# A change to a kernel

A Trainium2 kernel in raw Bass. Each change is traced through the code before it is run; then its result is given, and at the end why.

## The inputs

From the reference program:

~~~python
kernel_name = 'mk_xattn_ffn_d1_seqx_r2_4f4bd9'
~~~

The reference program's inputs, by name, type and shape:

~~~text
x: float32 [8, 512, 2048]
ctx_4096: float32 [8, 512, 2048]
L0_ffn_A_w: float32 [512, 2048]
L0_ffn_B_w: float32 [2048, 512]
L0_ffn_Wq_w: float32 [16, 2048]
L0_ffn_keys: float32 [64, 16]
~~~

## The kernel

This version passes the check below. Parts that the changes do not touch are left out, as marked.

~~~python
from contextlib import ExitStack
import numpy as np
import concourse.bass as bass
from concourse import mybir
F32 = mybir.dt.float32
F32R = mybir.dt.float32r
ALU = mybir.AluOpType
ACT = mybir.ActivationFunctionType
B, L, D = 8, 512, 2048
P = 128
CH = 512
GPB = D // CH
GROUPS = B * GPB
LT = L // P
CT = CH // P
TOPK = 12
NEG = -3.0e38
EPS = 1e-5
NFFN, EXPERTS, RANK, RDIM, TOPE = 512, 64, 8, 16, 16
SCALING = 2.0
TOKENS = B * L
TT = TOKENS // P
KD = D // P
KN = NFFN // P
RING = 4
ROWS = np.concatenate([np.arange(P), 255 - np.arange(P), 511 - np.arange(P), 256 + np.arange(P)])
LAST_ROW = 2 * P
def transform_tables():
    H = L // 2
    p = np.arange(P)
    cos, sin, pi = np.cos, np.sin, np.pi
    def alt(n):
        return 1.0 - 2.0 * (n % 2)
# ... lines 34 to 104 left out
    def cat(ms):
        return np.ascontiguousarray(np.concatenate(ms, 1).astype(np.float32))
# ... lines 107 to 110 left out
def build_program(nc, x, ctx, a_w, b_w, wq_w, keys, tables, out):
    with ExitStack() as st:
        place = [st]
        def sb(name, shape, dt=F32):
            return place[0].enter_context(nc.sbuf_tensor(name, shape, dt))
        def ps(name, shape):
            return place[0].enter_context(nc.psum_tensor(name, shape, F32))
        def sem(name):
            return st.enter_context(nc.semaphore(name))
        ident, pace = sb("ident", [P, P]), sb("pace", [P, 32])
        bn_x, norm_x = sb("bn_x", [P, LT, GPB, 6]), [sb(f"norm_x{n}", [P, LT, 2]) for n in range(2)]
        rstd2, shift2 = sb("rstd2", [P, TT]), sb("shift2", [P, TT])
# ... lines 123 to 143 left out
        rows = [sb(f"rows{n}", [P, D]) for n in range(RING)]
        xin = sb("xin", [P, D // 2])
        a_hi, a_lo = sb("a_hi", [P, KD, NFFN], F32R), sb("a_lo", [P, KD, NFFN], F32R)
        xt, xn = sb("xt", [P, 2, KD, P], F32R), sb("xn", [P, D])
# ... lines 148 to 171 left out
        even_copied, att_done, stored = sem("even_copied"), sem("att_done"), sem("stored")
        rows_loaded = [sem(f"rows_loaded{n}") for n in range(RING)]
        small_loaded, xin_loaded, out_stored = sem("small_loaded"), sem("xin_loaded"), sem("out_stored")
        part_hi, part_lo = sem("part_hi"), sem("part_lo")
        x2_added, stat2_step, root2_done, norm2_ready = (
            sem("x2_added"), sem("stat2_step"), sem("root2_done"), sem("norm2_ready"))
        xn_ready, tp_ready, tp_hi, tp_lo = sem("xn_ready"), sem("tp_ready"), sem("tp_hi"), sem("tp_lo")
# ... lines 179 to 188 left out
        out_rows = out.rearrange("b l d -> (b l) d").rearrange("(t p) d -> t p d", p=P)
        def quarter(r, off):
            return (3 + r + off) % GPB, (3 + r + off) // GPB
        def at_group(arr, k, r, off):
            q, later = quarter(r, off)
            return arr[bass.ds(k + later, 1), :, :, q * CH:(q + 1) * CH].rearrange("o p j c -> (o p) j c")
        def is_step(i, n):
            return isinstance(i, int) and i == n
        def evac_cyc(i, n):
            return n if is_step(i, 0) else 12 * i - 4 + n
        def evac_neg(i, n):
            return 4 + n if is_step(i, 0) else 12 * i + n
        def evac_wt(i, n):
            return 12 * i + 4 + n - (8 if is_step(i, GROUPS) else 0)
        def pair_x(i, n):
            return n if is_step(i, 0) else 8 * i - 6 + n
        def pair_w(i, n):
            return 8 * i - 4 + n - (2 if is_step(i, GROUPS) else 0)
        def pair_out(i, n):
            return 8 * i + n - (2 if is_step(i, GROUPS) else 0)
        def prod_x(i, n):
            return n if is_step(i, 0) else 6 * i - 4 + n
        def prod_w(i, n):
            return 6 * i - 2 + n - (2 if is_step(i, GROUPS) else 0)
        def corr_at(i, t, second):
            return 8 * i + 4 * (t // 2) + 2 * second + t % 2 + 1
        def topk_at(i, t, stage):
            return 24 * i + 12 * (t // 2) + 2 * stage + t % 2 + 1
        def exp_at(i, t, small):
            return 8 * i + 4 * (t // 2) + 2 * small + t % 2 + 1
        W_BLOCKS = (2, 3, 0, 1)
        SPLITS = 2
        NORM_OPS = 5
        def steps(eng, body):
            for r in (1, 2, 3):
                body(-1, r, True, r > 1, True, True)
            with eng.Fori(0, B - 2) as k:
                for r in range(4):
                    body(k, r, True, True, True, True)
            for r in range(4):
                body(B - 2, r, True, True, True, False)
            body(B - 1, 0, True, True, False, False)
            body(B - 1, 1, False, True, False, False)
        PARTS = 8
        def part_slot(n):
            return 2 + n % 2
        def part_count(n):
            return 16 * (n // 2 + 1)
        def part_of(n, a, b):
            if n < 4:
                return a[:, 4 * n:4 * n + 4, :].rearrange("p m c -> p (m c)")
            return b[:, n - 4, :, :].rearrange("p m c -> p (m c)")
        def tile_count(k, j):
            return 16 * (k + j // RING + 1 + (PARTS // 2 if j % RING >= 2 else 0))
        def tp_at(t, q):
            return 4 * t + q
        def out_at(t, q):
            return 4 * t + q
        def later_tile(u):
            return not (isinstance(u, int) and u + 2 >= TT)
        def each_tile(eng, body):
            body(-1, -1, 2, False, False, True)
            body(0, -1, 3, True, False, True)
            for r in range(RING):
                body(1 + r, 0, r, True, True, True)
            with eng.Fori(1, TT // RING - 1) as k:
                for r in range(RING):
                    body(RING * k + 1 + r, k, r, True, True, True)
            for r in range(RING):
                u = TT - RING + 1 + r
                body(u, TT // RING - 1, r, u < TT, True, u + 1 < TT)
        block = st.enter_context(nc.Block())
        @block.sync
        def _(sp):
            def load_x(k, r, off):
                sp.dma_start(xf[:], at_group(x_t, k, r, off)).then_inc(x_loaded, 16)
            def load_v(k, r, off):
                sp.dma_start(vf[:], at_group(ctx_t, k, r, off)).then_inc(v_loaded, 16)
            def load_last(k, r, off):
                q, later = quarter(r, off)
                row = ctx[bass.ds(k + later, 1), LAST_ROW:LAST_ROW + 1, q * CH:(q + 1) * CH].rearrange("o p c -> (o p) c")
                sp.dma_start(v_last[:], row.broadcast_to((P, CH))).then_inc(last_loaded, 16)
            def load_stat(k, r, dst, signal):
                sp.dma_start(dst, x_t[bass.ds(k + 2, 1), :, :, r * CH:(r + 1) * CH]
                             .rearrange("o p j c -> (o p) j c")).then_inc(signal, 16)
# ... lines 274 to 285 left out
            def body(k, r, a, b, f, s):
                i = 4 * k + 3 + r
                def next_stat():
                    sp.wait_ge(stat_used, LT * (i + 2))
                    load_stat(k, r, stat_in[:], stat_loaded)
# ... lines 291 to 306 left out
                if b:
                    sp.wait_ge(att_done, i)
                    sp.dma_start(at_group(att_t, k, r, -1), att_sb[:]).then_inc(stored, 16)
            def load_part(n):
                if n >= 2:
                    sp.wait_ge(part_hi, n - 1)
                    sp.wait_ge(part_lo, n - 1)
                slot = part_slot(n)
                sp.dma_start(rows[slot][:], a_w[n] if n < 4 else b_w[n - 4]).then_inc(rows_loaded[slot], 16)
            def load_xin(t, h):
                if not (is_step(t, 0) and h == 0):
                    sp.wait_ge(x2_added, 2 * t + h)
                sp.dma_start(xin[:], x_rows[bass.ds(t, 1), :, h * (D // 2):(h + 1) * (D // 2)]
                             .rearrange("o p d -> (o p) d")).then_inc(xin_loaded, 16)
            def first_tiles(i):
                sp.wait_ge(evac_ready, evac_neg(i, 3) + 1)
                sp.wait_ge(stat_used, LT * (i - 2))
                sp.wait_ge(stored, 16 * GPB)
                for t in range(2):
                    sp.dma_start(rows[t][:], out_rows[t]).then_inc(rows_loaded[t], 16)
                for n in range(2):
                    load_part(n)
                sp.wait_ge(prod_ready, prod_w(i, 3) + 1)
                sp.wait_ge(dc_put, i)
                for h in range(2):
                    load_xin(0, h)
            def first_parts(i):
                load_part(2)
                sp.wait_ge(prod_ready, prod_w(i, 3) + 1)
                sp.dma_start(wq[:].rearrange("p m r -> p (m r)"), wq_w).then_inc(small_loaded, 16)
                sp.dma_start(keys4[:], keys).then_inc(small_loaded, 16)
                load_xin(1, 0)
                load_part(3)
                load_part(4)
                load_xin(1, 1)
            steps(sp, body)
            for n in range(5, PARTS):
                load_part(n)
            sp.wait_ge(stored, 16 * GROUPS)
            for t in (2, 3):
                sp.wait_ge(part_hi, PARTS - 3 + t)
                sp.wait_ge(part_lo, PARTS - 3 + t)
                sp.dma_start(rows[t][:], out_rows[t]).then_inc(rows_loaded[t], 16)
            def tile_step(u, k, r, a, b, f):
                if later_tile(u) and not is_step(u, -1):
                    for h in range(2):
                        load_xin(u + 2, h)
                if b:
                    sp.wait_ge(out_taken, out_at(u - 1, 3) + 1)
                    sp.dma_start(out_rows[bass.ds(u - 1, 1)].rearrange("o p d -> (o p) d"), rows[r][:]).then_inc(out_stored, 16)
                if b and not (isinstance(u, int) and u + 3 >= TT):
                    sp.wait_ge(out_stored, 16 * u)
                    sp.dma_start(rows[r][:], out_rows[bass.ds(u + 3, 1)].rearrange("o p d -> (o p) d")).then_inc(rows_loaded[r], 16)
            each_tile(sp, tile_step)
            sp.wait_ge(out_stored, 16 * TT)
        @block.tensor
        def _(pe):
            def split_mm(out, lhs_hi, lhs_lo, rhs_hi, rhs_lo, start, stop):
                nc.tensor.matmul(out, lhs_hi, rhs_hi, start=start, stop=False)
                nc.tensor.matmul(out, lhs_hi, rhs_lo, start=False, stop=False)
                return nc.tensor.matmul(out, lhs_lo, rhs_hi, start=False, stop=stop)
            pe.wait_ge(fwd_loaded, 16)
            def body(k, r, a, b, f, s):
# ... lines 370 to 386 left out
                def x_spectrum(n):
# ... lines 388 to 391 left out
                    elif not is_step(i, 0):
                        if n == 0:
                            pe.wait_ge(even_copied, i - 1)
                        else:
                            pe.wait_ge(att_done, i - 1)
                    for part, (t, fold) in enumerate(((4, 0), (1, 3)) if n == 0 else ((2, 2), (3, 1))):
                        last = nc.tensor.matmul(pair_ps[:, 2 * n + part, :], fwd[:, t, :], xf[:, fold, :], start=True, stop=True)
                    last.then_inc(pair_ready, 1)
                def ctx_negacyclic():
                    for n in range(4):
                        if n < 3:
                            pe.wait_ge(evac_act, 6 * i + 3 + n)
                        else:
                            pe.wait_ge(evac_dve, 2 * i + 1)
                        t = 5 + 4 * (n // 2) + 2 * (n % 2)
                        first, second = (3, 1) if n % 2 == 0 else (0, 2)
                        nc.tensor.matmul(evac_ps[n % 2][:], fwd[:, t, :], vf[:, first, :], start=True, stop=False)
                        nc.tensor.matmul(evac_ps[n % 2][:], fwd[:, t + 1, :], vf[:, second, :], start=False, stop=True).then_inc(evac_ready, 1)
# ... lines 410 to 442 left out
                def weights_spectrum(n):
# ... lines 444 to 450 left out
                    else:
                        pe.wait_ge(att_done, i - 1)
                    if is_step(i, 1) and n == 0:
                        pe.wait_ge(tables_split, SPLITS)
# ... lines 455 to 462 left out
                    last.then_inc(pair_ready, 1)
                def out_rows(part, row, start, stop):
                    rows = ((0, 2, 5, 7), (1, 3, 4, 6))[part]
                    for h in range(2):
                        last = nc.tensor.matmul(pair_ps[:, 2 * part + h, :], back[:, 8 * h + 4 * part + rows.index(row), :],
                                                r_f[:, row, :], start=start, stop=stop)
                    return last
# ... lines 470 to 484 left out
                if b:
# ... lines 486 to 495 left out
                    pe.wait_ge(add_done, prod_w(i, 3) + 1)
                    out_rows(0, 2, False, True).then_inc(pair_ready, 1)
                    out_rows(1, 1, False, False)
                    out_rows(1, 3, False, True).then_inc(pair_ready, 1)
            steps(pe, body)
            def turn_tile(t, q):
                if q == 0:
                    pe.wait_ge(xn_ready, t + 1)
                n = tp_at(t, q)
                if not (isinstance(n, int) and n < 2):
                    pe.wait_ge(tp_lo, n - 1)
                for m in range(4):
                    last = nc.tensor.transpose(tp_ps[q % 2][:, m, :], xn[:, (4 * q + m) * P:(4 * q + m + 1) * P], ident[:])
                last.then_inc(tp_ready, 1)
            def tile_step(u, k, r, a, b, f):
                if a:
                    pe.wait_ge(tp_hi, tp_at(u, 3) + 1)
                    pe.wait_ge(tp_lo, tp_at(u, 3) + 1)
                    if is_step(u, 0):
                        pe.wait_ge(small_loaded, 32)
                        pe.wait_ge(part_hi, 4)
                        pe.wait_ge(part_lo, 4)
                    else:
                        pe.wait_ge(sc_copied, u)
                    for g in range(KD // 4):
                        for j in range(4):
                            kt = 4 * g + j
                            last = nc.tensor.matmul(sc_ps[32 * j:32 * j + 32, 0:2 * P], wq[:, kt, :], xt[:, :, kt, :].bitcast(F32),
                                                    start=g == 0, stop=g == KD // 4 - 1)
                    last.then_inc(q_ready, 1)
                if b:
                    if is_step(u, 1):
                        pe.wait_ge(att_done, GROUPS)
                    pe.wait_ge(zg_ready, u)
                    for m in range(KN):
                        last = nc.tensor.transpose(zt_ps[:, m, :], zg[:, m * P:(m + 1) * P], ident[:])
                    last.then_inc(zt_ready, 1)
                if a:
                    for kt in range(KD):
                        if kt == 4:
                            pe.wait_ge(q_copied, u + 1)
                            nc.tensor.matmul(sc_ps[:, 2 * P:2 * P + EXPERTS], q_sb[:, 0, :], keys4[:], start=True, stop=False)
                            nc.tensor.matmul(sc_ps[:, 2 * P:2 * P + EXPERTS], q_sb[:, 1, :], keys4[:], start=False, stop=True).then_inc(sc_ready, 1)
                        last = split_mm(z_ps[:], xt[:, 0, kt, :], xt[:, 1, kt, :], a_hi[:, kt, :], a_lo[:, kt, :],
                                        kt == 0, kt == KD - 1)
                    last.then_inc(z_ready, 1)
                def out_bank(q):
                    if is_step(u, 1) and q == 0:
                        pe.wait_ge(part_hi, PARTS)
                        pe.wait_ge(part_lo, PARTS)
                    if not (is_step(u, 1) and q < 2):
                        pe.wait_ge(out_taken, out_at(u - 1, q) - 1)
                    for m in range(KN):
                        last = split_mm(out_ps[q % 2][:], zt_hi[:, m, :], zt_lo[:, m, :],
                                        b_hi[:, q, m, :], b_lo[:, q, m, :], m == 0, m == KN - 1)
                    last.then_inc(out_ready, 1)
                if f:
                    turn_tile(u + 1, 0)
                    turn_tile(u + 1, 1)
                if b:
                    pe.wait_ge(zt_hi_done, u)
                    pe.wait_ge(zt_lo_done, u)
                    out_bank(0)
                if f:
                    turn_tile(u + 1, 2)
                if b:
                    out_bank(1)
                if f:
                    turn_tile(u + 1, 3)
                if b:
                    out_bank(2)
                    out_bank(3)
            each_tile(pe, tile_step)
        @block.vector
        def _(dve):
            held = [0]
            def hold(sem_, value):
                dve.wait_ge(sem_, value)
                nc.vector.memset(pace[:, held[0] % 32:held[0] % 32 + 1], 0.0)
                held[0] += 1
            def statistics(src, q, n, tiles=range(LT)):
                for j in tiles:
                    op = nc.vector.bn_stats(bn_x[:, j, q, :], src[:, j, :])
                    if n is not None:
                        op.then_inc(stat_used, 1)
            def means(m):
                mv, y = norm_x
                if not is_step(m, 0):
                    hold(norm_ready, NORM_OPS * m)
                for j in range(LT):
                    nc.vector.bn_aggr(mv[:, j, :], bn_x[:, j, :, :].rearrange("p g s -> p (g s)")).then_inc(norm_step, 1)
                dve.wait_ge(norm_step, 8 * m + 4)
                nc.vector.tensor_scalar(y[:, :, 0], mv[:, :, 1], EPS, -0.5, ALU.add, ALU.mult).then_inc(norm_step, 1)
                nc.vector.tensor_scalar(mv[:, :, 0], mv[:, :, 0], -1.0, None, ALU.mult).then_inc(norm_step, 1)
            def invert(m):
                mv, y = norm_x
                dve.wait_ge(root_done, m + 1)
                nc.vector.reciprocal(y[:, :, 1], y[:, :, 1]).then_inc(norm_step, 1)
                dve.wait_ge(norm_step, 8 * m + 7)
                nc.vector.tensor_scalar(mv[:, :, 1], y[:, :, 1], 1.5, None, ALU.mult).then_inc(norm_step, 1)
# ... lines 596 to 603 left out
            bn_x2 = bn_x[:, 0, :, :]
            def part_low(n):
                dve.wait_ge(part_hi, n + 1)
                nc.vector.tensor_tensor(part_of(n, a_lo, b_lo), rows[part_slot(n)][:],
                                        part_of(n, a_hi, b_hi).bitcast(F32), ALU.subtract).then_inc(part_lo, 1)
            def half_statistics(t, slot, h):
                dve.wait_ge(x2_added, 2 * t + h + 1)
                for q in (2 * h, 2 * h + 1):
                    nc.vector.bn_stats(bn_x2[:, q, :], rows[slot][:, q * 512:(q + 1) * 512]).then_inc(stat2_step, 1)
            def tile_mean(t):
                hold(stat2_step, 9 * t + 4)
                nc.vector.bn_aggr(mean2, bn_x2.rearrange("p g s -> p (g s)")).then_inc(stat2_step, 1)
                dve.wait_ge(stat2_step, 9 * t + 5)
                nc.vector.tensor_scalar(root2, mean2[:, 1:2], EPS, None, ALU.add).then_inc(stat2_step, 1)
            def tile_normalizer(t):
                col = bass.ds(t, 1)
                dve.wait_ge(root2_done, t + 1)
                nc.vector.reciprocal(near2, near2).then_inc(stat2_step, 1)
                dve.wait_ge(stat2_step, 9 * t + 7)
                nc.vector.tensor_tensor(root2, root2, near2, ALU.mult).then_inc(stat2_step, 1)
                dve.wait_ge(stat2_step, 9 * t + 8)
                nc.vector.scalar_tensor_tensor(root2, root2, -0.5, near2, ALU.mult, ALU.mult).then_inc(stat2_step, 1)
                dve.wait_ge(stat2_step, 9 * t + 9)
                nc.vector.scalar_tensor_tensor(rstd2[:, col], root2, 1.5, near2, ALU.add, ALU.mult).then_inc(norm2_ready, 1)
                dve.wait_ge(norm2_ready, 2 * t + 1)
                nc.vector.scalar_tensor_tensor(shift2[:, col], mean2[:, 0:1], -1.0, rstd2[:, col],
                                               ALU.mult, ALU.mult).then_inc(norm2_ready, 1)
            def body(k, r, a, b, f, s):
                i = 4 * k + 3 + r
                cur, before = (r + 1) % 2, r % 2
                def products(idx, pair, vs, plus_one):
                    c_ps, s_ps = (pair_ps[:, 2 * pair + part, :].unsqueeze(1).broadcast_to((P, 2, CH)) for part in range(2))
                    slot = prod[:, pair, :, :]
                    if not (isinstance(idx, int) and idx < 2):
                        dve.wait_ge(add_done, idx - 1)
                    if plus_one:
                        nc.vector.scalar_tensor_tensor(slot[:, 0:2, :], c_ps, 1.0, vs[:, 0:2, :], ALU.add, ALU.mult)
                    else:
                        nc.vector.tensor_tensor(slot[:, 0:2, :], c_ps, vs[:, 0:2, :], ALU.mult)
                    nc.vector.tensor_tensor(slot[:, 2:4, :], s_ps, vs[:, 1:3, :], ALU.mult).then_inc(prod_ready, 1)
                def evac_sin(n):
                    dve.wait_ge(evac_ready, evac_neg(i, 2 * n + 1) + 1)
                    if n == 0:
                        if is_step(i, 0):
                            dve.wait_ge(tables_loaded, 16 * 5)
                        dve.wait_ge(last_loaded, 16 * (i + 1))
                    nc.vector.scalar_tensor_tensor(v_neg[cur][:, 3 * n + 1, :], v_last[:], ones[:, n:n + 1], evac_ps[1][:],
                                                   ALU.mult, ALU.add).then_inc(evac_dve, 1)
                def sums_of(tiles):
                    for second in (0, 1):
                        for t in tiles:
                            even, odd = lag_ps[t % 2][:, 0:L // 2], e[:, t, L // 2:L]
                            if not second:
                                dve.wait_ge(odd_copied, CT * i + t + 1)
                                op = nc.vector.tensor_tensor(e[:, t, 0:L // 2], even, odd, ALU.add)
                            else:
                                dve.wait_ge(corr_summed, corr_at(i, t, 0))
                                op = nc.vector.tensor_tensor(odd[:, 1:], even[:, 1:], odd[:, 1:], ALU.subtract)
                            op.then_inc(corr_summed, 1)
                def topk(t, stage):
                    if stage == 0:
                        hold(corr_summed, corr_at(i, t, 1))
                        op = nc.vector.max(top[:, t, 0:8], e[:, t, :])
                    elif stage == 1:
                        dve.wait_ge(topk_step, topk_at(i, t, 0))
                        op = nc.vector.tensor_scalar(neg_max[:, t:t + 1], top[:, t, 0:1], -1.0, None, ALU.mult)
                    elif stage == 2:
                        op = nc.vector.match_replace(pick[:, t, :], top[:, t, 0:8], e[:, t, :], NEG)
                    elif stage == 3:
                        hold(topk_step, topk_at(i, t, 2))
                        op = nc.vector.max(top[:, t, 8:16], pick[:, t, :])
                    elif stage == 4:
                        dve.wait_ge(topk_step, topk_at(i, t, 3))
                        op = nc.vector.memset(top[:, t, TOPK:16], NEG)
                    else:
                        hold(topk_step, topk_at(i, t, 4))
                        op = nc.vector.match_replace(pick[:, t, :], top[:, t, 8:16], pick[:, t, :], NEG)
                    op.then_inc(topk_step, 1)
                def choose(t):
                    dve.wait_ge(exp_done, exp_at(i, t, True))
                    nc.vector.reciprocal(inv_sum[:, t:t + 1], exp_sum[:, t:t + 1]).then_inc(inv_done, 1)
                    dve.wait_ge(topk_step, topk_at(i, t, 5))
                    nc.vector.scalar_tensor_tensor(e[:, t, :], pick[:, t, :], NEG, e[:, t, :],
                                                   ALU.is_equal, ALU.mult).then_inc(picked, 1)
                def topk_stages(pair, stages):
                    for stage in stages:
                        for t in pair:
                            topk(t, stage)
                def first_statistics():
                    if not is_step(i, 0):
                        dve.wait_ge(stat_loaded, 16 * (i + 2))
                        statistics(stat_in, r, i, (0, 1))
                if a:
                    for n in range(2):
                        dve.wait_ge(pair_ready, pair_x(i, n) + 1)
# ... lines 699 to 745 left out
                if last_step:
                    part_low(1)
                    part_low(2)
                    half_statistics(0, 0, 0)
                    half_statistics(0, 0, 1)
                    tile_mean(0)
                    part_low(3)
                    tile_normalizer(0)
                if a:
                    topk_stages((0, 1), range(6))
                    for t in (0, 1):
                        choose(t)
                    sums_of((2, 3))
                    topk_stages((2, 3), range(4))
                if b:
                    dve.wait_ge(even_copied, i)
                    dve.wait_ge(pair_ready, pair_out(i, 1) + 1)
                    if not is_step(i, 1):
                        dve.wait_ge(stored, 16 * (i - 1))
                    nc.vector.tensor_tensor(att_sb[:, 0:2, :], even_sb[:], pair_ps[:, 2:4, :], ALU.add)
                    nc.vector.tensor_tensor(att_sb[:, 2:4, :], even_sb[:], pair_ps[:, 2:4, :], ALU.subtract).then_inc(att_done, 1)
                if a:
                    topk_stages((2, 3), (4, 5))
                    for t in (2, 3):
                        choose(t)
            steps(dve, body)
            dve.wait_ge(stored, 16 * GROUPS)
            def tile_step(u, k, r, a, b, f):
                if a:
                    dve.wait_ge(sc_ready, u + 1)
                    nc.vector.tensor_copy(scores[:], sc_ps[:, 2 * P:2 * P + EXPERTS]).then_inc(sc_copied, 1)
                    hold(sc_copied, u + 1)
                    nc.vector.max(best[:, 0:8], scores[:]).then_inc(route_step, 1)
                    dve.wait_ge(route_step, 5 * u + 1)
                    nc.vector.tensor_scalar(best_neg[:], best[:, 0:1], -1.0, None, ALU.mult).then_inc(route_step, 1)
                    nc.vector.match_replace(rest[:], best[:, 0:8], scores[:], NEG).then_inc(route_step, 1)
# ... lines 782 to 790 left out
                    nc.vector.reciprocal(gate_inv[:], gate_sum[:]).then_inc(gate_step, 1)
                    dve.wait_ge(gate_step, 2 * u + 1)
                    dve.wait_ge(route_step, 5 * u + 5)
                    nc.vector.tensor_scalar(gate[:], rest[:], NEG, gate_inv[:], ALU.is_equal, ALU.mult).then_inc(gate_step, 1)
                    dve.wait_ge(gate_step, 2 * u + 2)
                    nc.vector.tensor_tensor(gate[:], gate[:], score_exp[:], ALU.mult).then_inc(gate_ready, 1)
                if is_step(u, 0):
                    part_low(6)
                    part_low(7)
                if later_tile(u):
                    half_statistics(u + 2, (r + 3) % RING, 0)
                if a:
                    dve.wait_ge(gate_ready, u + 1)
                    dve.wait_ge(z_ready, u + 1)
                    if b:
                        dve.wait_ge(zt_ready, u)
                    nc.vector.tensor_tensor(zg[:].rearrange("p (e r) -> p e r", r=RANK),
                                            z_ps[:].rearrange("p (e r) -> p e r", r=RANK),
                                            gate[:].unsqueeze(2).broadcast_to((P, EXPERTS, RANK)), ALU.mult).then_inc(zg_ready, 1)
                def tile_low(q):
                    if f:
                        n = tp_at(u + 1, q)
                        dve.wait_ge(tp_hi, n + 1)
                        part = slice(4 * q, 4 * q + 4)
                        nc.vector.tensor_tensor(xt[:, 1, part, :], tp_ps[q % 2][:], xt[:, 0, part, :].bitcast(F32),
                                                ALU.subtract).then_inc(tp_lo, 1)
                def add_out(q):
                    if b:
                        cols = slice(q * 512, (q + 1) * 512)
                        dve.wait_ge(out_ready, out_at(u - 1, q) + 1)
                        nc.vector.scalar_tensor_tensor(rows[r][:, cols], out_ps[q % 2][:], SCALING, rows[r][:, cols],
                                                       ALU.mult, ALU.add).then_inc(out_taken, 1)
                tile_low(0)
                tile_low(1)
                if later_tile(u):
                    half_statistics(u + 2, (r + 3) % RING, 1)
                    tile_mean(u + 2)
                add_out(0)
                if later_tile(u):
                    tile_normalizer(u + 2)
                tile_low(2)
                add_out(1)
                tile_low(3)
                if is_step(u, -1):
                    part_low(4)
                    part_low(5)
                add_out(2)
                add_out(3)
            each_tile(dve, tile_step)
        @block.scalar
        def _(act):
            def norm(k, r, off, tiles):
                for j in tiles:
                    t = slice(j, j + 1)
                    nc.scalar.activation(xf[:, j, :], xf[:, j, :], ACT.Identity, bias=shift[:, t], scale=rstd[:, t]).then_inc(normed, 1)
            def norm_inputs(k, r, off):
                act.wait_ge(x_loaded, 16 * (4 * k + 3 + r + off) + 16)
                act.wait_ge(norm_ready, NORM_OPS * (k + quarter(r, off)[1]) + NORM_OPS)
            def root(m):
                act.wait_ge(norm_step, 8 * m + 5)
                nc.scalar.activation(norm_x[1][:, :, 1], norm_x[1][:, :, 0], ACT.Sqrt, scale=-2.0).then_inc(root_done, 1)
            def part_high(n):
                act.wait_ge(rows_loaded[part_slot(n)], part_count(n))
                nc.scalar.activation(part_of(n, a_hi, b_hi), rows[part_slot(n)][:], ACT.Copy).then_inc(part_hi, 1)
            def tile_root(t):
                act.wait_ge(stat2_step, 9 * t + 6)
                nc.scalar.activation(norm_x[1][:, 0, 1:2], norm_x[1][:, 0, 0:1], ACT.Sqrt).then_inc(root2_done, 1)
            root(0)
            norm_inputs(-1, 1, 0)
            norm(-1, 1, 0, range(LT))
            def body(k, r, a, b, f, s):
                i = 4 * k + 3 + r
                cur, before = (r + 1) % 2, r % 2
                def evac_from(bank, n, dst):
                    act.wait_ge(evac_ready, n + 1)
                    nc.scalar.activation(dst, evac_ps[bank][:], ACT.Copy).then_inc(evac_act, 1)
                def minus(dst, src, n):
                    act.wait_ge(evac_act, n)
                    nc.scalar.activation(dst, src, ACT.Copy, scale=-1.0).then_inc(minus_done, 1)
                def weigh(g, t):
                    act.wait_ge(inv_done, CT * g + t + 1)
                    act.wait_ge(picked, CT * g + t + 1)
                    nc.scalar.activation(e[:, t, :], e[:, t, :], ACT.Copy, scale=inv_sum[:, t:t + 1]).then_inc(weighted, 1)
                def odd_copies(tiles):
                    for t in tiles:
                        act.wait_ge(lag_ready, CT * i + t + 1)
                        nc.scalar.activation(e[:, t, L // 2:L], lag_ps[t % 2][:, L // 2:L], ACT.Copy).then_inc(odd_copied, 1)
                def big_exp(t):
                    act.wait_ge(topk_step, topk_at(i, t, 2))
                    nc.scalar.activation(e[:, t, :], e[:, t, :], ACT.Exp, bias=neg_max[:, t:t + 1]).then_inc(exp_done, 1)
                def top_exp(g, t):
                    act.wait_ge(topk_step, topk_at(g, t, 3))
                    nc.scalar.activation(exp_top[:, t, :], top[:, t, 0:TOPK], ACT.Exp, bias=neg_max[:, t:t + 1],
                                         accum_out=exp_sum[:, t:t + 1]).then_inc(exp_done, 1)
                if a:
                    if b and not is_step(i, 1):
                        act.wait_ge(prod_ready, prod_w(i - 1, 3) + 1)
                    for part in range(2):
                        evac_from(part, evac_cyc(i, part), v_cyc[cur][:, part, :])
                if b:
                    for t in (2, 3):
                        top_exp(i - 1, t)
                if a:
                    for part in range(2):
                        evac_from(part, evac_cyc(i, 2 + part), v_cyc[cur][:, 3 + part, :])
                    for n in range(2):
                        minus(v_cyc[cur][:, 3 * n + 2, :], v_cyc[cur][:, 3 * n, :], 6 * i + 2 * n + 1)
                if b:
                    for t in (2, 3):
                        weigh(i - 1, t)
                if a:
                    evac_from(0, evac_neg(i, 0), v_neg[cur][:, 0, :])
                    minus(v_neg[cur][:, 2, :], v_neg[cur][:, 0, :], 6 * i + 5)
                    evac_from(0, evac_neg(i, 2), v_neg[cur][:, 3, :])
# ... lines 905 to 930 left out
                if a:
                    for t in (0, 1):
                        big_exp(t)
                    for t in (0, 1):
                        top_exp(i, t)
                    odd_copies((2, 3))
                    for t in (0, 1):
                        weigh(i, t)
                if is_step(i, GROUPS):
                    part_high(2)
                    tile_root(0)
                    part_high(3)
                if b:
                    act.wait_ge(pair_ready, pair_out(i, 0) + 1)
                    if not is_step(i, 1):
                        act.wait_ge(att_done, i - 1)
                    nc.scalar.activation(even_sb[:], pair_ps[:, 0:2, :], ACT.Copy).then_inc(even_copied, 1)
                if a:
                    for t in (2, 3):
                        big_exp(t)
            steps(act, body)
            act.wait_ge(att_done, GROUPS)
            act.wait_ge(stored, 16 * GROUPS)
            def tile_step(u, k, r, a, b, f):
                if a:
                    act.wait_ge(q_ready, u + 1)
                    if b:
                        act.wait_ge(sc_ready, u)
                    nc.scalar.activation(q_sb[:].rearrange("p s t -> p (s t)"), sc_ps[:, 0:2 * P], ACT.Copy).then_inc(q_copied, 1)
                if f:
                    act.wait_ge(norm2_ready, 2 * (u + 1) + 2)
                    if a:
                        act.wait_ge(tp_ready, tp_at(u, 3) + 1)
                    t = bass.ds(u + 1, 1)
                    nc.scalar.activation(xn[:], rows[(r + 2) % RING][:], ACT.Identity, bias=shift2[:, t],
                                         scale=rstd2[:, t]).then_inc(xn_ready, 1)
                if b:
                    act.wait_ge(zt_ready, u)
                    if not is_step(u, 1):
                        act.wait_ge(out_ready, out_at(u - 2, 3) + 1)
                    nc.scalar.activation(zt_hi[:], zt_ps[:], ACT.Copy).then_inc(zt_hi_done, 1)
                if a:
                    act.wait_ge(route_step, 5 * u + 3)
                    if b:
                        act.wait_ge(gate_ready, u)
                    nc.scalar.activation(score_exp[:], scores[:], ACT.Exp, bias=best_neg[:]).then_inc(gate_exp, 1)
                    act.wait_ge(route_step, 5 * u + 4)
                    nc.scalar.activation(best_exp[:], best[:], ACT.Exp, bias=best_neg[:], accum_out=gate_sum[:]).then_inc(gate_exp, 1)
                if is_step(u, 0):
                    part_high(6)
                    part_high(7)
                if f:
                    for q in range(4):
                        if q == 0 and a:
                            act.wait_ge(z_ready, u + 1)
                        act.wait_ge(tp_ready, tp_at(u + 1, q) + 1)
                        nc.scalar.activation(xt[:, 0, 4 * q:4 * q + 4, :], tp_ps[q % 2][:], ACT.Copy).then_inc(tp_hi, 1)
                        if q == 2 and later_tile(u):
                            tile_root(u + 2)
                if is_step(u, -1):
                    part_high(4)
                    part_high(5)
            each_tile(act, tile_step)
        @block.gpsimd
        def _(pool):
            def fold_x(g):
                pool.wait_ge(normed, LT * g + LT)
                if is_step(g, 1):
                    pool.wait_ge(x_ready, 1)
                else:
                    pool.wait_ge(v_ready, max(g, 1) if isinstance(g, int) else g)
                nc.gpsimd.tensor_tensor(half_fold[:, 0:2, :], xf[:, 0:2, :], xf[:, 2:4, :], ALU.add)
                nc.gpsimd.tensor_tensor(half_fold[:, 2:4, :], xf[:, 0:2, :], xf[:, 2:4, :], ALU.subtract).then_inc(x_half, 1)
                pool.wait_ge(x_half, g + 1)
                nc.gpsimd.tensor_tensor(xf[:, 0:2, :], half_fold[:, 0:4:2, :], half_fold[:, 1:4:2, :], ALU.add)
                nc.gpsimd.tensor_tensor(xf[:, 2:4, :], half_fold[:, 0:4:2, :], half_fold[:, 1:4:2, :], ALU.subtract).then_inc(x_ready, 1)
            def fold_v(g):
                pool.wait_ge(v_loaded, 16 * g + 16)
                if not is_step(g, 0):
                    pool.wait_ge(x_ready, g + 1)
                nc.gpsimd.tensor_tensor(half_fold[:, 0:2, :], vf[:, 0:2, :], vf[:, 2:4, :], ALU.add)
                nc.gpsimd.tensor_tensor(half_fold[:, 2:4, :], vf[:, 0:2, :], vf[:, 2:4, :], ALU.subtract).then_inc(v_half, 1)
                pool.wait_ge(v_half, g + 1)
                nc.gpsimd.tensor_tensor(vf[:, 0:2, :], half_fold[:, 0:4:2, :], half_fold[:, 1:4:2, :], ALU.add)
                nc.gpsimd.tensor_tensor(vf[:, 2:4, :], half_fold[:, 0:4:2, :], half_fold[:, 1:4:2, :], ALU.subtract).then_inc(v_ready, 1)
            def add_products(idx, slot, dst):
                pool.wait_ge(prod_ready, idx + 1)
                nc.gpsimd.tensor_tensor(dst, prod[:, slot, 0:2, :], prod[:, slot, 2:4, :], ALU.add).then_inc(add_done, 1)
            def fold_w(g, t):
                pool.wait_ge(weighted, CT * g + t + 1)
                up, down = e[:, t, 1:L // 2], e[:, t, L // 2 + 1:L]
                nc.gpsimd.tensor_tensor(pick[:, t, 1:L // 2], up, down, ALU.add).then_inc(w_folded, 1)
                nc.gpsimd.tensor_tensor(pick[:, t, L // 2 + 1:L], up, down, ALU.subtract).then_inc(w_folded, 1)
                nc.gpsimd.tensor_copy(pick[:, t, 0:L:L // 2], e[:, t, L // 2::-(L // 2)]).then_inc(w_folded, 1)
# ... lines 1025 to 1038 left out
            def add_x(t, k, j):
                buf = rows[j % RING]
                pool.wait_ge(rows_loaded[j % RING], tile_count(k, j))
                for h in range(2):
                    cols = slice(h * (D // 2), (h + 1) * (D // 2))
                    pool.wait_ge(xin_loaded, 16 * (2 * t + h + 1))
                    nc.gpsimd.tensor_tensor(buf[:, cols], xin[:], buf[:, cols], ALU.add).then_inc(x2_added, 1)
# ... lines 1046 to 1076 left out
            def tile_step(u, k, r, a, b, f):
                if later_tile(u) and not is_step(u, -1):
                    add_x(u + 2, k, 3 + r)
            each_tile(pool, tile_step)
_INS = ["x", "ctx_4096", "L0_ffn_A_w", "L0_ffn_B_w", "L0_ffn_Wq_w", "L0_ffn_keys"]
# ... lines 1082 to 1095 left out
def kernel(**inputs):
# ... lines 1097 to 1102 left out
    for name in _INS:
        a = _np.ascontiguousarray(laid_out(name, _np.asarray(inputs[name])))
        arrays[f"in_{name}_dram"] = a
        args.append(nc.dram_tensor(f"in_{name}_dram", a.shape, _mybir.dt.from_np(a.dtype), kind="ExternalInput").ap())
    for name, a in transform_tables().items():
        arrays[f"table_{name}_dram"] = a
        tabs[name] = nc.dram_tensor(f"table_{name}_dram", a.shape, _mybir.dt.float32, kind="ExternalInput").ap()
    out = nc.dram_tensor("out_0_dram", (B, L, D), _mybir.dt.float32, kind="ExternalOutput").ap()
# ... lines 1111 to 1114 left out
~~~

## The check

Each version is built for the chip and then run in the instruction-level simulator with its race detector on. The run must end, and the outputs must be finite and agree with the reference within bounds. A version can fail by a data race, a semaphore race, a deadlock, NaN or inf, wrong values, a read of memory that it has not written, or a refusal by the build. The simulator fills memory that was never written with NaN and refuses most reads of bytes that still belong to an earlier tile.

## Change 1, to the kernel above

~~~diff
--- before.py
+++ after.py
@@ -347,10 +347,12 @@
                 sp.wait_ge(part_hi, PARTS - 3 + t)
                 sp.wait_ge(part_lo, PARTS - 3 + t)
                 sp.dma_start(rows[t][:], out_rows[t]).then_inc(rows_loaded[t], 16)
+            load_xin(2, 0)
             def tile_step(u, k, r, a, b, f):
                 if later_tile(u) and not is_step(u, -1):
-                    for h in range(2):
-                        load_xin(u + 2, h)
+                    load_xin(u + 2, 1)
+                if later_tile(u + 1) and not is_step(u, -1):
+                    load_xin(u + 3, 0)
                 if b:
                     sp.wait_ge(out_taken, out_at(u - 1, 3) + 1)
                     sp.dma_start(out_rows[bass.ds(u - 1, 1)].rearrange("o p d -> (o p) d"), rows[r][:]).then_inc(out_stored, 16)
@@ -513,8 +515,6 @@
                     pe.wait_ge(tp_lo, tp_at(u, 3) + 1)
                     if is_step(u, 0):
                         pe.wait_ge(small_loaded, 32)
-                        pe.wait_ge(part_hi, 4)
-                        pe.wait_ge(part_lo, 4)
                     else:
                         pe.wait_ge(sc_copied, u)
                     for g in range(KD // 4):
@@ -532,6 +532,9 @@
                     last.then_inc(zt_ready, 1)
                 if a:
                     for kt in range(KD):
+                        if is_step(u, 0) and kt % 4 == 0:
+                            pe.wait_ge(part_hi, kt // 4 + 1)
+                            pe.wait_ge(part_lo, kt // 4 + 1)
                         if kt == 4:
                             pe.wait_ge(q_copied, u + 1)
                             nc.tensor.matmul(sc_ps[:, 2 * P:2 * P + EXPERTS], q_sb[:, 0, :], keys4[:], start=True, stop=False)
@@ -689,6 +692,10 @@
                     for stage in stages:
                         for t in pair:
                             topk(t, stage)
+                def choose_last():
+                    topk_stages((2, 3), (4, 5))
+                    for t in (2, 3):
+                        choose(t)
                 def first_statistics():
                     if not is_step(i, 0):
                         dve.wait_ge(stat_loaded, 16 * (i + 2))
@@ -749,14 +756,16 @@
                     half_statistics(0, 0, 0)
                     half_statistics(0, 0, 1)
                     tile_mean(0)
+                    tile_normalizer(0)
                     part_low(3)
-                    tile_normalizer(0)
                 if a:
                     topk_stages((0, 1), range(6))
                     for t in (0, 1):
                         choose(t)
                     sums_of((2, 3))
                     topk_stages((2, 3), range(4))
+                if is_step(i, GROUPS - 1):
+                    choose_last()
                 if b:
                     dve.wait_ge(even_copied, i)
                     dve.wait_ge(pair_ready, pair_out(i, 1) + 1)
@@ -764,14 +773,13 @@
                         dve.wait_ge(stored, 16 * (i - 1))
                     nc.vector.tensor_tensor(att_sb[:, 0:2, :], even_sb[:], pair_ps[:, 2:4, :], ALU.add)
                     nc.vector.tensor_tensor(att_sb[:, 2:4, :], even_sb[:], pair_ps[:, 2:4, :], ALU.subtract).then_inc(att_done, 1)
-                if a:
-                    topk_stages((2, 3), (4, 5))
-                    for t in (2, 3):
-                        choose(t)
+                if a and not is_step(i, GROUPS - 1):
+                    choose_last()
             steps(dve, body)
-            dve.wait_ge(stored, 16 * GROUPS)
             def tile_step(u, k, r, a, b, f):
                 if a:
+                    if is_step(u, 0):
+                        dve.wait_ge(stored, 16 * GROUPS)
                     dve.wait_ge(sc_ready, u + 1)
                     nc.vector.tensor_copy(scores[:], sc_ps[:, 2 * P:2 * P + EXPERTS]).then_inc(sc_copied, 1)
                     hold(sc_copied, u + 1)
@@ -794,11 +802,6 @@
                     nc.vector.tensor_scalar(gate[:], rest[:], NEG, gate_inv[:], ALU.is_equal, ALU.mult).then_inc(gate_step, 1)
                     dve.wait_ge(gate_step, 2 * u + 2)
                     nc.vector.tensor_tensor(gate[:], gate[:], score_exp[:], ALU.mult).then_inc(gate_ready, 1)
-                if is_step(u, 0):
-                    part_low(6)
-                    part_low(7)
-                if later_tile(u):
-                    half_statistics(u + 2, (r + 3) % RING, 0)
                 if a:
                     dve.wait_ge(gate_ready, u + 1)
                     dve.wait_ge(z_ready, u + 1)
@@ -822,20 +825,22 @@
                                                        ALU.mult, ALU.add).then_inc(out_taken, 1)
                 tile_low(0)
                 tile_low(1)
+                add_out(0)
+                tile_low(2)
+                if later_tile(u):
+                    half_statistics(u + 2, (r + 3) % RING, 0)
+                add_out(1)
+                tile_low(3)
                 if later_tile(u):
                     half_statistics(u + 2, (r + 3) % RING, 1)
                     tile_mean(u + 2)
-                add_out(0)
+                if is_step(u, -1) or is_step(u, 0):
+                    part_low(2 * u + 6)
+                    part_low(2 * u + 7)
+                add_out(2)
+                add_out(3)
                 if later_tile(u):
                     tile_normalizer(u + 2)
-                tile_low(2)
-                add_out(1)
-                tile_low(3)
-                if is_step(u, -1):
-                    part_low(4)
-                    part_low(5)
-                add_out(2)
-                add_out(3)
             each_tile(dve, tile_step)
         @block.scalar
         def _(act):
@@ -855,6 +860,11 @@
             def tile_root(t):
                 act.wait_ge(stat2_step, 9 * t + 6)
                 nc.scalar.activation(norm_x[1][:, 0, 1:2], norm_x[1][:, 0, 0:1], ACT.Sqrt).then_inc(root2_done, 1)
+            def norm_tile(t, slot):
+                act.wait_ge(norm2_ready, 2 * t + 2)
+                col = bass.ds(t, 1)
+                nc.scalar.activation(xn[:], rows[slot][:], ACT.Identity, bias=shift2[:, col],
+                                     scale=rstd2[:, col]).then_inc(xn_ready, 1)
             root(0)
             norm_inputs(-1, 1, 0)
             norm(-1, 1, 0, range(LT))
@@ -887,7 +897,7 @@
                         act.wait_ge(prod_ready, prod_w(i - 1, 3) + 1)
                     for part in range(2):
                         evac_from(part, evac_cyc(i, part), v_cyc[cur][:, part, :])
-                if b:
+                if b and a:
                     for t in (2, 3):
                         top_exp(i - 1, t)
                 if a:
@@ -895,7 +905,7 @@
                         evac_from(part, evac_cyc(i, 2 + part), v_cyc[cur][:, 3 + part, :])
                     for n in range(2):
                         minus(v_cyc[cur][:, 3 * n + 2, :], v_cyc[cur][:, 3 * n, :], 6 * i + 2 * n + 1)
-                if b:
+                if b and a:
                     for t in (2, 3):
                         weigh(i - 1, t)
                 if a:
@@ -936,60 +946,63 @@
                     odd_copies((2, 3))
                     for t in (0, 1):
                         weigh(i, t)
+                if is_step(i, GROUPS - 1):
+                    for t in (2, 3):
+                        big_exp(t)
+                    for t in (2, 3):
+                        top_exp(i, t)
+                    for t in (2, 3):
+                        weigh(i, t)
                 if is_step(i, GROUPS):
                     part_high(2)
                     tile_root(0)
+                    norm_tile(0, 0)
                     part_high(3)
                 if b:
                     act.wait_ge(pair_ready, pair_out(i, 0) + 1)
                     if not is_step(i, 1):
                         act.wait_ge(att_done, i - 1)
                     nc.scalar.activation(even_sb[:], pair_ps[:, 0:2, :], ACT.Copy).then_inc(even_copied, 1)
-                if a:
+                if a and not is_step(i, GROUPS - 1):
                     for t in (2, 3):
                         big_exp(t)
             steps(act, body)
-            act.wait_ge(att_done, GROUPS)
-            act.wait_ge(stored, 16 * GROUPS)
             def tile_step(u, k, r, a, b, f):
                 if a:
                     act.wait_ge(q_ready, u + 1)
                     if b:
                         act.wait_ge(sc_ready, u)
                     nc.scalar.activation(q_sb[:].rearrange("p s t -> p (s t)"), sc_ps[:, 0:2 * P], ACT.Copy).then_inc(q_copied, 1)
-                if f:
-                    act.wait_ge(norm2_ready, 2 * (u + 1) + 2)
-                    if a:
-                        act.wait_ge(tp_ready, tp_at(u, 3) + 1)
-                    t = bass.ds(u + 1, 1)
-                    nc.scalar.activation(xn[:], rows[(r + 2) % RING][:], ACT.Identity, bias=shift2[:, t],
-                                         scale=rstd2[:, t]).then_inc(xn_ready, 1)
+                if f and a:
+                    act.wait_ge(tp_ready, tp_at(u, 3) + 1)
+                    norm_tile(u + 1, (r + 2) % RING)
                 if b:
                     act.wait_ge(zt_ready, u)
                     if not is_step(u, 1):
                         act.wait_ge(out_ready, out_at(u - 2, 3) + 1)
                     nc.scalar.activation(zt_hi[:], zt_ps[:], ACT.Copy).then_inc(zt_hi_done, 1)
                 if a:
+                    if is_step(u, 0):
+                        act.wait_ge(stored, 16 * GROUPS)
                     act.wait_ge(route_step, 5 * u + 3)
                     if b:
                         act.wait_ge(gate_ready, u)
                     nc.scalar.activation(score_exp[:], scores[:], ACT.Exp, bias=best_neg[:]).then_inc(gate_exp, 1)
                     act.wait_ge(route_step, 5 * u + 4)
                     nc.scalar.activation(best_exp[:], best[:], ACT.Exp, bias=best_neg[:], accum_out=gate_sum[:]).then_inc(gate_exp, 1)
-                if is_step(u, 0):
-                    part_high(6)
-                    part_high(7)
                 if f:
                     for q in range(4):
                         if q == 0 and a:
                             act.wait_ge(z_ready, u + 1)
                         act.wait_ge(tp_ready, tp_at(u + 1, q) + 1)
                         nc.scalar.activation(xt[:, 0, 4 * q:4 * q + 4, :], tp_ps[q % 2][:], ACT.Copy).then_inc(tp_hi, 1)
-                        if q == 2 and later_tile(u):
-                            tile_root(u + 2)
                 if is_step(u, -1):
-                    part_high(4)
-                    part_high(5)
+                    act.wait_ge(att_done, GROUPS)
+                if is_step(u, -1) or is_step(u, 0):
+                    part_high(2 * u + 6)
+                    part_high(2 * u + 7)
+                if later_tile(u):
+                    tile_root(u + 2)
             each_tile(act, tile_step)
         @block.gpsimd
         def _(pool):
~~~

### Trace

1. Hunks in order.
 - Sync: `load_xin(2, 0)` is issued before the tile loop. Each step then loads half 1 of tile u+2 and half 0 of tile u+3 (`xin`, `xin_loaded`, `x2_added`).
 - PE, u=0: the `part_hi`/`part_lo` 4 waits move from the wq matmuls into the `z_ps` loop, one pair per four kt.
 - DVE: `choose_last` is new and runs before the attention add at i=GROUPS-1. `tile_normalizer(0)` goes before `part_low(3)`. The `stored` wait moves to u=0. `half_statistics`, `tile_mean`, `tile_normalizer` and `part_low(4..7)` are reordered inside `tile_step`.
 - ACT: `norm_tile` is new, and `norm_tile(0, 0)` runs in step GROUPS. `top_exp`/`weigh` for t=2,3 run one step earlier for the last group. The `att_done` and `stored` waits move. `part_high(6)`, `part_high(7)` and `tile_root` move to the end of the step.

2. Sync, `xin`. `load_xin(t, h)` waits for `x2_added` at 2t+h, so the single buffer is free when it is refilled.
 - At u=0 the loads are (2,1), which waits for 5, and (3,0), which waits for 6. At u=1 they are (3,1) at 7 and (4,0) at 8.
 - In the Fori, u runs to 28, which issues (31,0). At u=29, (31,1) is issued, and `later_tile(30)` is false, so no load of tile 32 appears.
 - The sequence of halves is unchanged. The wait for 2(u+3) needs `add_x(u+2)`, whose row load was issued at step u-1. No slot fault here.

3. PE, u=0. Part n (n<4) fills kt 4n..4n+3 by `a[:, 4 * n:4 * n + 4, :]`. The wait for `kt // 4 + 1` before kt=0, 4, 8, 12 covers exactly the part about to be read. The wq matmuls read only `wq` and `xt`, covered by `small_loaded` 32 and `tp_hi`/`tp_lo` 4. Closed.

4. Last group's choose. Does the DVE/ACT exchange at i=GROUPS-1 close?
 - ACT runs big_exp(2,3), which need topk stage 2, then top_exp(2,3), which need stage 3, then weigh(2,3), which need `inv_done` and `picked`.
 - DVE has done stages 0..3 before `choose_last`. It does stages 4 and 5, then waits for `exp_at(i, t, True)` = 8i+4+2+t%2+1. The increments come in the order big, big, top, top, which matches.
 - Stage 4's memset covers `top[:, t, TOPK:16]` and top_exp reads 0:TOPK, so they are disjoint.
 - ACT then copies `even_sb`, for which DVE waits after its chooses. The old calls in step GROUPS are skipped by `if b and a`, so `exp_done` and `weighted` keep their totals. Closed.

5. Step GROUPS. ACT runs part_high(2), tile_root(0), norm_tile(0,0), part_high(3). DVE runs part_low(1), part_low(2) (`part_hi` 3), statistics, tile_mean(0), tile_normalizer(0) (`root2_done` 1), then part_low(3) (`part_hi` 4). `norm_tile` waits for `norm2_ready` 2, which tile_normalizer(0) supplies before DVE needs part_high(3). No cycle.

6. Does the early write of `xn`, or of `xt` and `q_sb` before the moved `att_done`/`stored` waits, touch live attention buffers? The allocations of the attention scope are left out, so this cannot be settled and carries no weight.

7. DVE at u=-1 (r=2). The order is tile_low(0), tile_low(1), tile_low(2), half_statistics(1, slot 1, 0), tile_low(3), half_statistics(1, slot 1, 1), tile_mean(1), part_low(4), part_low(5), tile_normalizer(1).
 - Tile 1 sits in `rows[1]`, loaded in `first_tiles`, and shares nothing with part slots 2 and 3.
 - ACT does four tp_hi, `att_done`, part_high(4), part_high(5), tile_root(1). tile_root waits for `stat2_step` 15, given by tile_mean(1) before part_low(4). This completes, with `part_lo` at 6.

8. DVE at u=0 (k=-1, r=3). Does anything before the new place of `part_low(6)` depend on it? The old code ran part_low(6) and part_low(7) before `half_statistics(u + 2, ...)`. The new code reaches them only after both halves of `half_statistics(2, 2, ·)` and tile_mean(2).
 - The first half waits `dve.wait_ge(x2_added, 2 * t + h + 1)` = 5.
 - Increment 5 is `add_x(2, -1, 6)` on Pool. It waits for `rows_loaded[2]` at `tile_count(-1, 6)` = 16 * (-1 + 1 + 1 + 4) = 80.
 - Slot 2 receives parts 0, 2, 4, 6, which gives 64. The fifth load, tile 2, brings 80.
 - That load follows `sp.wait_ge(part_lo, PARTS - 3 + t)` with t=2, which is 7.

9. Can `part_lo` reach 7 by another route? Each `part_low(n)` adds one, and there are eight parts. The count is 6 after part_low(5), and the seventh increment is part_low(6). That instruction stands on the DVE queue behind the wait for `x2_added` 5. The Trainium skill's PSUM page calls the VectorE queue strict FIFO, so it cannot pass the wait.

10. The cycle is: DVE waits for `x2_added` 5; Pool waits for `rows_loaded[2]` 80; sync waits for `part_lo` 7; `part_low(6)` waits behind DVE. `load_xin(2, 0)` also stands behind the same sync wait, so half 0 of tile 2 is never loaded into `xin` either. Slot 2's part 6 itself is loaded (`part_hi` 5, `part_lo` 5), so only its consumption by DVE is missing.

11. Does an earlier wait stop u=0 before this point?
 - z needs `part_lo` 4, which has been reached.
 - ACT's `route_step` waits are fed by DVE.
 - tile_low(0..2) of tile 1 need `norm_tile(1)`, fed by tile_normalizer(1).
 - The `stored` 16*GROUPS wait on DVE needs only sync stores, which come before the `part_lo` 7 wait.
 - So DVE does arrive at `half_statistics(2, 2, 0)` and stops there.

12. Weighing: the circular wait is built from fixed counts and holds on every schedule. The aliasing question of step 6 is only possible and depends on unprinted lines. The forecast is that the kernel hangs in tile step u=0, with DVE waiting for `x2_added` 5 and sync for `part_lo` 7.

Verdict before the run: it deadlocks (chance of passing: 2 in 100).

### Result

The version deadlocked.

~~~text
DeadlockException: Deadlock detected!
simulate(): machine quiescent with 18 timeline(s) still parked — deadlock:
  core 0 I-10119: parked on SemWait { wait: SyncWait { sync_type: semaphore, id: 142, ant_name: Some("rows_loaded2"), wait_mode: sem_ge_imm, wait_value: Some(80), wait_reg: None }, receive_overhead_ns: 8 }
  core 0 I-2650: parked on SemWait { wait: SyncWait { sync_type: semaphore, id: 156, ant_name: Some("tp_lo"), wait_mode: sem_ge_imm, wait_value: Some(8), wait_reg: None }, receive_overhead_ns: 12 }
  core 0 I-333: parked on SemWait { wait: SyncWait { sync_type: semaphore, id: 148, ant_name: Some("part_lo"), wait_mode: sem_ge_imm, wait_value: Some(7), wait_reg: None }, receive_overhead_ns: 0 }
  core 0 I-6758: parked on SemWait { wait: SyncWait { sync_type: semaphore, id: 149, ant_name: Some("x2_added"), wait_mode: sem_ge_imm, wait_value: Some(5), wait_reg: None }, receive_overhead_ns: 7 }
[cut]
~~~

## Trying a fix

Steps 8 to 10 found it: I-6758 is DVE at `x2_added` 5, I-10119 Pool at `rows_loaded2` 80, I-333 sync at `part_lo` 7. Sync also needs `part_lo` 8 before `load_xin(2, 0)`, so `part_low(6)` and `part_low(7)` must both precede tile 2's first half.

~~~diff
--- before.py
+++ after.py
@@ -828,4 +828,7 @@
                 add_out(0)
                 tile_low(2)
+                if is_step(u, -1) or is_step(u, 0):
+                    part_low(2 * u + 6)
+                    part_low(2 * u + 7)
                 if later_tile(u):
                     half_statistics(u + 2, (r + 3) % RING, 0)
@@ -835,7 +838,4 @@
                     half_statistics(u + 2, (r + 3) % RING, 1)
                     tile_mean(u + 2)
-                if is_step(u, -1) or is_step(u, 0):
-                    part_low(2 * u + 6)
-                    part_low(2 * u + 7)
                 add_out(2)
                 add_out(3)
~~~

DVE now raises `part_lo` to 8 before it waits for `x2_added` 5. ACT reaches `part_high(6)` after four evacuations, and `turn_tile(1, 3)` needs only `tp_lo` 6, which `tile_low(1)` gives, so no new cycle forms. At u=-1 the same argument holds with `tp_lo` 2. Counts stay the same. The remaining risk is a hidden race: `norm_tile(0, 0)` and the transposes now run ahead of the old `att_done` and `stored` waits, over unprinted allocations. Chance of passing: 82 in 100.

The patched version passed the check.

The run confirms that the cycle is gone and that no second fault shows in the simulator, the early `norm_tile(0, 0)` included; the patched version was not run on a chip. The patch cures the fault and keeps the rest of the change. Both `part_low` calls now precede `tile_low(3)`. At u=-1 they also precede the statistics of tile 1, which did not need them. The printed lines show no other place to mend.

## Why change 1 failed

The rule that decides the case comes from the code: an engine runs its stream in order, so a wait must not stand ahead of the instruction whose increment it depends on through other engines. The original kernel was protected by running `part_low(6)` and `part_low(7)` before `half_statistics(u + 2, (r + 3) % RING, 0)`.

A chip would hang too: the Trainium skill's page "Debugging Trainium Hangs" lists unsatisfiable semaphore waits as a usual cause of a hang. Not run.

The trace in hindsight. The forecast was right, by the real cause. Steps 8 to 10 decided it, and their 5, 80, 64, 7 and 6 recount correctly.

Step 2 is false in one detail: "whose row load was issued at step u-1". For u=0 and u=1 the rows of tiles 2 and 3 are loaded by `for t in (2, 3)` before the tile loop; the statement holds from u=2. Steps 8 to 10 use the right place.

Steps 11 and 12 do not say where PE stops; the `tp_lo` 8 wait in the message is likely PE's at the top of u=1, a consequence of the cycle, since DVE stopped before `tile_low(3)`. Step 11 leans on partly unprinted routing lines for `route_step`; the message agrees that DVE got as far as `x2_added` 5. Step 6 rested on left-out allocations, and the failing run did not settle it. The patched version keeps those early writes and passed, so the check found no fault in them.

To carry over. When an instruction whose increment others wait for, such as a consumer that frees a shared slot, is moved later in one engine's stream, follow each wait now ahead of it back through the loads and other engines, with counts, and check that none needs the moved instruction's own increment.
